# A change to a kernel

A Trainium2 kernel in raw Bass. Each change is traced through the code before it is run; then its result is given, and at the end why.

## The inputs

From the reference program:

~~~python
kernel_name = 'mk_dlrm_tower_d1_rec_r8_5de726'
~~~

The reference program's inputs, by name, type and shape:

~~~text
dense_ctx: float32 [1024, 16]
ids: int32 [1024, 32]
tbl_0: float32 [125000, 64]
tbl_1: float32 [125000, 64]
tbl_2: float32 [12500, 64]
tbl_3: float32 [1250, 64]
tbl_4: float32 [1000, 64]
tbl_5: float32 [1000, 64]
tbl_6: float32 [12500, 64]
tbl_7: float32 [1000, 64]
tbl_8: float32 [1250, 64]
tbl_9: float32 [1250, 64]
tbl_10: float32 [125000, 64]
tbl_11: float32 [12500, 64]
tbl_12: float32 [1250, 64]
tbl_13: float32 [1000, 64]
tbl_14: float32 [12500, 64]
tbl_15: float32 [1250, 64]
tbl_16: float32 [1250, 64]
tbl_17: float32 [1250, 64]
tbl_18: float32 [1000, 64]
tbl_19: float32 [1250, 64]
tbl_20: float32 [1250, 64]
tbl_21: float32 [1250, 64]
tbl_22: float32 [1250, 64]
tbl_23: float32 [1000, 64]
tbl_24: float32 [1000, 64]
tbl_25: float32 [1000, 64]
tbl_26: float32 [1250, 64]
tbl_27: float32 [12500, 64]
tbl_28: float32 [12500, 64]
tbl_29: float32 [1250, 64]
tbl_30: float32 [12500, 64]
tbl_31: float32 [1250, 64]
W_top1: float32 [512, 512]
b_top1: float32 [512]
W_top2: float32 [512, 256]
b_top2: float32 [256]
W_top3: float32 [256, 1]
L0_rec_kernel: float32 [64, 496, 64]
~~~

## The kernel

This version passes the check below. Lines that stand in the diff are not repeated here, as marked.

~~~python
from contextlib import ExitStack
import numpy as np
import concourse.bass as bass
from concourse import mybir
F32 = mybir.dt.float32
F32R = mybir.dt.float32r
I32 = mybir.dt.int32
ALU = mybir.AluOpType
ACT = mybir.ActivationFunctionType
P = 128
BATCH, FIELDS, EMBED, DENSE = 1024, 32, 64, 16
HIDDEN1, HIDDEN2 = 512, 256
HALVES = 2
HB = BATCH // HALVES
SUBS = HB // P
TILES = BATCH // P
COUPLES = FIELDS // 2
BLOCKS = [(j, m) for j in range(1, FIELDS) for m in range((j + 1) // 2)]
# ... lines 19 to 60 stand in the diff
        def sb(name, shape, dt=F32):
            return ctx.enter_context(nc.sbuf_tensor(name, shape, dt))
        def pb(name, shape):
            return ctx.enter_context(nc.psum_tensor(name, shape, F32))
        def sem(name):
            return ctx.enter_context(nc.semaphore(name))
        ids_sb = sb("ids_sb", [P, TILES, FIELDS], I32)
        ident_sb = sb("ident_sb", [P, P])
        sel_sb = sb("sel_sb", [P, GROUP_QUADS, 32])
        b1_sb = sb("b1_sb", [P, MT1])
        b2_sb = sb("b2_sb", [P, MT2])
        w1_sb = sb("w1_sb", [P, GROUPS, HIDDEN1])
        w2_sb = sb("w2_sb", [P, MT1, HIDDEN2])
        w3_sb = sb("w3_sb", [P, MT2])
        gathered = sb("gathered", [P, G_RING, SUBS, P])
        k_raw = sb("k_raw", [P, K_RING, CHUNK_QUADS, QUAD * P])
        k_hi = sb("k_hi", [P, S_RING, QUAD * P], F32R)
# ... lines 78 to 92 stand in the diff
        couple_gathered = [sem(f"couple_gathered{i}") for i in range(G_RING)]
# ... lines 94 to 165 stand in the diff
                    for t in range(SUBS):
                        f = 2 * m + s
                        pool.indirect_dma_start(
# ... lines 169 to 367 stand in the diff
            selector[s * EMBED:(s + 1) * EMBED, n, 2 * n + s] = 1.0
    dense = get["dense_ctx"].reshape(P, TILES, DENSE).transpose(2, 1, 0).reshape(DENSE, BATCH)
    arrays = {
        "ids": get["ids"],
        "dense_rows": dense,
        "k_blocks": k_blocks.reshape(EMBED, -1),
        "w1": get["W_top1"][order.ravel()],
        "b1": get["b_top1"].reshape(MT1, P).T,
        "w2": get["W_top2"],
        "b2": get["b_top2"].reshape(MT2, P).T,
        "w3": get["W_top3"].reshape(MT2, P).T,
        "ident": np.eye(P, dtype=np.float32),
        "selector": selector.reshape(P, -1),
    }
    arrays |= {f"tbl_{f}": get[f"tbl_{f}"] for f in range(FIELDS)}
    arrays = {f"in_{name}": np.ascontiguousarray(a) for name, a in arrays.items()}
    nc = bacc.Bacc("TRN2", target_bir_lowering=False, num_devices=1)
    aps = {name[3:]: nc.dram_tensor(name, a.shape, mybir.dt.from_np(a.dtype), kind="ExternalInput").ap()
           for name, a in arrays.items()}
    y = nc.dram_tensor("out_y", (BATCH, 1), F32, kind="ExternalOutput").ap()
    tables = [aps.pop(f"tbl_{f}") for f in range(FIELDS)]
    interaction_tower(nc, tables=tables, y=y, **aps)
    r = run_bass_kernel_spmd(nc, [arrays], core_ids=[0])
    return r.results[0]["out_y"]
~~~

## The check

Each version is built for the chip and then run in the instruction-level simulator with its race detector on. The run must end, and the outputs must be finite and agree with the reference within bounds. A version can fail by a data race, a semaphore race, a deadlock, NaN or inf, wrong values, a read of memory that it has not written, or a refusal by the build. The simulator fills memory that was never written with NaN and refuses most reads of bytes that still belong to an earlier tile.

## Change 1, to the kernel above

~~~diff
--- before.py
+++ after.py
@@ -19,42 +19,70 @@
 NBLK = len(BLOCKS)
 QUAD = 4
 QUADS = NBLK // QUAD
-DUOS = NBLK // 2
 GROUP_QUADS = P // (2 * QUAD)
 GROUPS = QUADS // GROUP_QUADS
+MT1, MT2 = HIDDEN1 // P, HIDDEN2 // P
+K_RING, S_RING, E_RING, G_RING, Y_RING, B_RING = 3, 6, 4, 8, 4, 5
+LOAD_AHEAD, HI_AHEAD, LO_AHEAD = 8, 3, 2
 CHUNK_QUADS = 4
-CHUNKS = QUADS // CHUNK_QUADS
-MT1, MT2 = HIDDEN1 // P, HIDDEN2 // P
-K_RING, S_RING, E_RING, G_RING, Y_RING = 3, 6, 3, 8, 4
-HI_AHEAD, LO_AHEAD = 3, 2
+SHARED_COUPLES = 10
+SHARED_FROM = SHARED_COUPLES ** 2 // QUAD
+PASSES = [(h, q) for h in range(HALVES) for q in range(SHARED_FROM)]
+ALONE = len(PASSES)
+PASSES += [(h, q) for q in range(SHARED_FROM, QUADS) for h in range(HALVES)]
+NPASS = len(PASSES)
+def split_of(x):
+    return x if x < ALONE else ALONE + (x - ALONE) // HALVES
+SPLITS = [q for x, (h, q) in enumerate(PASSES) if x < ALONE or h == 0]
+FIRST_PASS = [next(x for x in range(NPASS) if split_of(x) == s) for s in range(len(SPLITS))]
+LAST_PASS = [max(x for x in range(NPASS) if split_of(x) == s) for s in range(len(SPLITS))]
+LOADS = [(first, min(CHUNK_QUADS, end - first))
+         for start, end in ((0, SHARED_FROM), (SHARED_FROM, ALONE), (ALONE, len(SPLITS)))
+         for first in range(start, end, CHUNK_QUADS)]
+LOAD_OF = [(n, s - first) for n, (first, count) in enumerate(LOADS) for s in range(first, first + count)]
+ORDER = [(h, m) for h in range(HALVES) for m in range(SHARED_COUPLES)]
+ORDER += [(h, m) for m in range(SHARED_COUPLES, COUPLES) for h in range(HALVES)]
+NCOUPLE = len(ORDER)
+def used_by(n):
+    h, m = ORDER[n]
+    blocks = [QUAD * x + c for x, (ph, q) in enumerate(PASSES) if ph == h
+              for c in range(QUAD) if BLOCKS[QUAD * q + c][0] // 2 == m]
+    return blocks[0] // QUAD, blocks[-1] // QUAD, blocks[-1] + 1
+USED_BY = [used_by(n) for n in range(NCOUPLE)]
+DIRECT = 6
+COUPLE_AHEAD, COUPLE_AHEAD_B = 3, 4
+def couple_pass(n):
+    ahead = 0 if n < DIRECT else COUPLE_AHEAD_B if n < 2 * SHARED_COUPLES else COUPLE_AHEAD
+    at = max(USED_BY[n][0] - ahead, 0)
+    return max(at, USED_BY[n - E_RING][1]) if n >= E_RING else at
+COUPLES_AT = [[n for n in range(NCOUPLE) if couple_pass(n) == x] for x in range(NPASS)]
+def moved_count(n):
+    return sum(k >= DIRECT for k in range(n % E_RING, n + 1, E_RING))
+G0, G1, G2 = 20, 2.5, 60
+L1, L2, L3 = 30, 3, 90
+def gather_pass(n):
+    pace = int(G0 + G1 * (n - 2 * SHARED_COUPLES + 6)) if n >= 2 * SHARED_COUPLES - 6 else 0
+    return max(pace, couple_pass(n - G_RING) + 1 if n >= G_RING else 0)
+GATHERS_AT = [[n for n in range(NCOUPLE) if gather_pass(n) == x] for x in range(NPASS)]
+def lo_by_pool(s):
+    x = FIRST_PASS[s]
+    return x >= L3 or x >= L1 and s % L2 == 0
+def lo_count(s, pool):
+    return sum(lo_by_pool(k) == pool for k in range(s + 1))
+def splits_at(x, ahead):
+    return [s for s, first in enumerate(FIRST_PASS) if max(first - ahead, 0) == x]
+FILLED = [(x, h, q // GROUP_QUADS) for x, (h, q) in enumerate(PASSES) if q % GROUP_QUADS == GROUP_QUADS - 1]
+FILLED_INDEX = {(h, g): i for i, (_, h, g) in enumerate(FILLED)}
 def pair_index(i, j):
     return i * (2 * FIELDS - i - 1) // 2 + j - i - 1
-def z_row(q, s):
-    g, r = divmod(q, GROUP_QUADS * QUAD)
+def z_row(b, s):
+    g, r = divmod(b, GROUP_QUADS * QUAD)
     return g, 32 * (r % QUAD) + 2 * (r // QUAD) + s
-LONE = [q for q, (j, m) in enumerate(BLOCKS) if 2 * m + 1 == j]
-FIRST_BLOCK = [next(q for q, (j, _) in enumerate(BLOCKS) if j // 2 == m) for m in range(COUPLES)]
-END_BLOCK = FIRST_BLOCK[1:] + [NBLK]
-def couple_quad(h, m):
-    need = h * QUADS + FIRST_BLOCK[m] // QUAD
-    ahead = 0 if h == 0 and m < 6 else 2
-    return max(need - ahead, 0)
-COUPLES_AT = [[] for _ in range(HALVES * QUADS)]
-for _h in range(HALVES):
-    for _m in range(COUPLES):
-        COUPLES_AT[couple_quad(_h, _m)].append((_h, _m))
-def lo_by_pool(q):
-    h, n = divmod(q, QUADS)
-    return n >= 26 and n % 2 == 0 if h == 0 else n >= 24
-def lo_count(q, pool):
-    return sum(lo_by_pool(n) == pool for n in range(q + 1))
-def gather_quad(n):
-    return couple_quad(*divmod(n - G_RING, COUPLES)) + 1 if n >= G_RING else 0
-GATHERS_AT = [[n for n in range(HALVES * COUPLES) if gather_quad(n) == q] for q in range(HALVES * QUADS)]
-HEAD_AT = {QUADS + 3 + n: ("l1", n) for n in range(MT1)}
-HEAD_AT |= {QUADS + 3 + MT1 + 2 + n: ("l2", n) for n in range(MT2)}
-HEAD_AT[QUADS + 3 + MT1 + 2 + MT2 + 2] = ("l3", 0)
-HEAD_STEPS = MT1 + MT2 + 1
+LONE = [b for b, (j, m) in enumerate(BLOCKS) if 2 * m + 1 == j]
+PIECES = [("l1", h, n) for h in range(HALVES) for n in range(MT1)]
+PIECES += [("l2", h, n) for h in range(HALVES) for n in range(MT2)]
+PIECES += [("l3", h, 0) for h in range(HALVES)]
+PIECE = {piece: i for i, piece in enumerate(PIECES)}
 def interaction_tower(nc, ids, tables, dense_rows, k_blocks, w1, b1, w2, b2, w3, ident, selector, y):
     ctx = ExitStack()
     with ctx:
@@ -78,15 +106,18 @@
         k_lo = sb("k_lo", [P, S_RING, QUAD * P], F32R)
         emb = sb("emb", [P, HALVES, COUPLES, HB])
         split = sb("split", [P, E_RING, 2, HB], F32R)
-        prod = sb("prod", [P, Y_RING, 2 * HB])
-        z_sb = sb("z_sb", [P, GROUPS, HB])
-        h1_sb = sb("h1_sb", [P, MT1, HB])
-        h2_sb = sb("h2_sb", [P, MT2, HB])
-        y_sb = sb("y_sb", [P, TILES])
-        bil = [pb(f"bil{i}", [P, 2 * HB]) for i in range(2)]
-        z_ps = [pb(f"z_ps{i}", [P, HB]) for i in range(2)]
+        couple_hi = sb("couple_hi", [P, 2, HB], F32R)
+        couple_lo = sb("couple_lo", [P, 2, HB], F32R)
+        prod = sb("prod", [P, Y_RING, 2, HB])
+        z_sb = sb("z_sb", [P, HALVES, GROUPS, HB])
+        y_sb = sb("y_sb", [P, HALVES, SUBS])
+        h1_sb = prod[:, :, :, :].rearrange("p (h a) b n -> p h (a b) n", h=HALVES)
+        h2_sb = k_raw[:, 0, :, :].rearrange("p (h t) n -> p h t n", h=HALVES)
+        bil = pb("bil", [P, B_RING, HB])
+        z_ps = [pb(f"z_ps{h}", [P, HB]) for h in range(HALVES)]
         couple_ps = pb("couple_ps", [P, HB])
-        head_ps = pb("head_ps", [P, HB])
+        l1_banks = [bil[:, i, :] for i in range(B_RING)] + [couple_ps[:, :], z_ps[0][:, :], z_ps[1][:, :]]
+        head_banks = l1_banks + l1_banks[:len(PIECES) - len(l1_banks)]
         ids_loaded = sem("ids_loaded")
         consts_loaded = sem("consts_loaded")
         head_loaded = sem("head_loaded")
@@ -94,72 +125,87 @@
         k_loaded = [sem(f"k_loaded{i}") for i in range(K_RING)]
         couple_transposed = sem("couple_transposed")
         emb_kept = sem("emb_kept")
+        emb_hi = sem("emb_hi")
         emb_lo = sem("emb_lo")
+        emb_moved = [sem(f"emb_moved{i}") for i in range(E_RING)]
         k_hi_ready = sem("k_hi_ready")
         k_lo_by_dve = sem("k_lo_by_dve")
         k_lo_by_pool = sem("k_lo_by_pool")
         block_done = sem("block_done")
         duo_multiplied = sem("duo_multiplied")
-        quad_reduced = sem("quad_reduced")
+        pass_reduced = sem("pass_reduced")
         z_copied = sem("z_copied")
-        dense_placed = [sem(f"dense_placed{g}") for g in range(GROUPS)]
+        dense_placed = [sem(f"dense_placed{i}") for i in range(len(FILLED))]
         head_done = sem("head_done")
         head_kept = sem("head_kept")
         y_stored = sem("y_stored")
-        def rows_placed(h, g):
-            return 16 * (h + 1) * sum(z_row(q, 1)[0] == g for q in LONE)
-        def wait_lo(engine, q):
-            if lo_by_pool(q):
-                engine.wait_ge(k_lo_by_pool, lo_count(q, True))
+        def wait_lo(engine, s):
+            if lo_by_pool(s):
+                engine.wait_ge(k_lo_by_pool, lo_count(s, True))
             else:
-                engine.wait_ge(k_lo_by_dve, lo_count(q, False))
+                engine.wait_ge(k_lo_by_dve, lo_count(s, False))
         block = ctx.enter_context(nc.Block())
         @block.sync
         def _(sp):
             sp.dma_start(ids_sb[:, :, :], ids.rearrange("(p t) f -> p t f", p=P)).then_inc(ids_loaded, 16)
-            def load_chunk(n):
+            def load_weights(n):
                 if n >= K_RING:
-                    last = (n - K_RING + 1) * CHUNK_QUADS - 1
+                    last = sum(LOADS[n - K_RING]) - 1
                     sp.wait_ge(k_hi_ready, last + 1)
                     sp.wait_ge(k_lo_by_dve, lo_count(last, False))
                     if lo_count(last, True):
                         sp.wait_ge(k_lo_by_pool, lo_count(last, True))
-                c = n % CHUNKS
-                src = k_blocks[:, c * CHUNK_QUADS * QUAD * P:(c + 1) * CHUNK_QUADS * QUAD * P]
+                first, count = LOADS[n]
+                width = QUAD * P
+                src = k_blocks[:, SPLITS[first] * width:(SPLITS[first] + count) * width]
                 for d in range(2):
-                    dst = k_raw[d * EMBED:(d + 1) * EMBED, n % K_RING, :, :].rearrange("p q n -> p (q n)")
+                    dst = k_raw[d * EMBED:(d + 1) * EMBED, n % K_RING, 0:count, :].rearrange("p q n -> p (q n)")
                     sp.dma_start(dst, src).then_inc(k_loaded[n % K_RING], 16)
-            def place_dense(group):
-                h, g = divmod(group, GROUPS)
-                sp.wait_ge(z_copied, group + 1)
-                for f, q in enumerate(LONE):
-                    zg, row = z_row(q, 1)
+            def move_lo(n):
+                sp.wait_ge(emb_lo, n + 1)
+                sp.dma_start(split[EMBED:P, n % E_RING, 0, :].bitcast(F32), couple_lo[0:EMBED, n % 2, :].bitcast(F32))\
+                  .then_inc(emb_moved[n % E_RING], 16)
+                sp.dma_start(split[0:EMBED, n % E_RING, 1, :].bitcast(F32), couple_lo[EMBED:P, n % 2, :].bitcast(F32))\
+                  .then_inc(emb_moved[n % E_RING], 16)
+            def place_dense(i):
+                _, h, g = FILLED[i]
+                sp.wait_ge(z_copied, i + 1)
+                for f, b in enumerate(LONE):
+                    zg, row = z_row(b, 1)
                     if zg == g:
-                        sp.dma_start(z_sb[row:row + 1, g, :], dense_rows[f:f + 1, h * HB:(h + 1) * HB])\
-                          .then_inc(dense_placed[g], 16)
-            load_chunk(0)
+                        sp.dma_start(z_sb[row:row + 1, h, g, :], dense_rows[f:f + 1, h * HB:(h + 1) * HB])\
+                          .then_inc(dense_placed[i], 16)
+            load_weights(0)
             sp.dma_start(ident_sb[:, :], ident).then_inc(consts_loaded, 16)
             sp.dma_start(sel_sb[:, :, :], selector.rearrange("p (k c) -> p k c", c=32)).then_inc(consts_loaded, 16)
-            load_chunk(1)
-            load_chunk(2)
+            load_weights(1)
+            load_weights(2)
             sp.dma_start(w1_sb[:, :, :], w1.rearrange("(g p) n -> p g n", p=P)).then_inc(head_loaded, 16)
             sp.dma_start(w2_sb[:, :, :], w2.rearrange("(g p) n -> p g n", p=P)).then_inc(head_loaded, 16)
             sp.dma_start(w3_sb[:, :], w3).then_inc(head_loaded, 16)
             sp.dma_start(b1_sb[:, :], b1).then_inc(head_loaded, 16)
             sp.dma_start(b2_sb[:, :], b2).then_inc(head_loaded, 16)
-            for n in range(K_RING, HALVES * CHUNKS):
-                group, left = divmod(n - 3, GROUP_QUADS // CHUNK_QUADS)
-                if left == 0 and group >= 1:
-                    place_dense(group - 1)
-                load_chunk(n)
-            place_dense(HALVES * GROUPS - 1)
-            sp.wait_ge(head_kept, HALVES * HEAD_STEPS)
-            sp.dma_start(y.rearrange("(p t) o -> p (t o)", p=P), y_sb[:, :]).then_inc(y_stored, 16)
+            for x in range(NPASS):
+                for n in COUPLES_AT[x]:
+                    if n >= DIRECT:
+                        move_lo(n)
+                for i, (last, _, _) in enumerate(FILLED):
+                    if last + 2 == x:
+                        place_dense(i)
+                for n, (first, _) in enumerate(LOADS):
+                    if n >= K_RING and FIRST_PASS[first] - LOAD_AHEAD == x:
+                        load_weights(n)
+            for i, (last, _, _) in enumerate(FILLED):
+                if last + 2 >= NPASS:
+                    place_dense(i)
+            sp.wait_ge(head_kept, len(PIECES))
+            sp.dma_start(y.rearrange("(p t) o -> p (t o)", p=P), y_sb[:, :, :].rearrange("p h t -> p (h t)"))\
+              .then_inc(y_stored, 16)
             sp.wait_ge(y_stored, 16)
         @block.gpsimd
         def _(pool):
             def gather_couple(n):
-                h, m = divmod(n, COUPLES)
+                h, m = ORDER[n]
                 if n >= G_RING:
                     pool.wait_ge(couple_transposed, n - G_RING + 1)
                 for s in range(2):
@@ -169,199 +215,216 @@
                             gathered[:, n % G_RING, t, s * EMBED:(s + 1) * EMBED], None, tables[f],
                             bass.IndirectOffsetOnAxis(ap=ids_sb[:, h * SUBS + t, f:f + 1], axis=0),
                         ).then_inc(couple_gathered[n % G_RING], 16)
-            def split_lo(q):
-                chunk = q // CHUNK_QUADS
-                pool.wait_ge(k_hi_ready, q + 1)
-                pool.tensor_tensor(k_lo[:, q % S_RING, :], k_raw[:, chunk % K_RING, q % CHUNK_QUADS, :],
-                                   k_hi[:, q % S_RING, :].bitcast(F32), ALU.subtract).then_inc(k_lo_by_pool, 1)
+            def split_lo(s):
+                load, at = LOAD_OF[s]
+                pool.wait_ge(k_hi_ready, s + 1)
+                pool.tensor_tensor(k_lo[:, s % S_RING, :], k_raw[:, load % K_RING, at, :],
+                                   k_hi[:, s % S_RING, :].bitcast(F32), ALU.subtract).then_inc(k_lo_by_pool, 1)
             pool.wait_ge(ids_loaded, 16)
-            for q in range(HALVES * QUADS):
-                for n in GATHERS_AT[q]:
+            for x in range(NPASS):
+                for n in GATHERS_AT[x]:
                     gather_couple(n)
-                if q + LO_AHEAD < HALVES * QUADS and lo_by_pool(q + LO_AHEAD):
-                    split_lo(q + LO_AHEAD)
+                for s in splits_at(x, LO_AHEAD):
+                    if lo_by_pool(s):
+                        split_lo(s)
         @block.scalar
         def _(act):
-            def split_hi(q):
-                chunk = q // CHUNK_QUADS
-                act.wait_ge(k_loaded[chunk % K_RING], 32 * (chunk // K_RING + 1))
-                if q >= S_RING:
-                    act.wait_ge(block_done, QUAD * (q - S_RING + 1))
-                act.activation(k_hi[:, q % S_RING, :], k_raw[:, chunk % K_RING, q % CHUNK_QUADS, :], ACT.Copy)\
+            def split_hi(s):
+                load, at = LOAD_OF[s]
+                act.wait_ge(k_loaded[load % K_RING], 32 * (load // K_RING + 1))
+                if s >= S_RING:
+                    act.wait_ge(block_done, QUAD * (LAST_PASS[s - S_RING] + 1))
+                act.activation(k_hi[:, s % S_RING, :], k_raw[:, load % K_RING, at, :], ACT.Copy)\
                    .then_inc(k_hi_ready, 1)
-            def keep_couple(h, m):
-                n = h * COUPLES + m
+            def keep_couple(n):
+                h, m = ORDER[n]
                 act.wait_ge(couple_transposed, n + 1)
                 if n >= E_RING:
-                    ph, pm = divmod(n - E_RING, COUPLES)
-                    act.wait_ge(block_done, ph * NBLK + END_BLOCK[pm])
-                act.activation(emb[:, h, m, :], couple_ps[:, :], ACT.Copy)
-                if m > 0:
-                    act.activation(split[0:EMBED, n % E_RING, 0, :], couple_ps[0:EMBED, :], ACT.Copy)
-                act.activation(split[EMBED:P, n % E_RING, 1, :], couple_ps[EMBED:P, :], ACT.Copy).then_inc(emb_kept, 1)
-            def copy_z(group):
-                act.wait_ge(quad_reduced, (group + 1) * GROUP_QUADS)
-                if group >= GROUPS:
-                    act.wait_ge(head_done, (group // GROUPS - 1) * HEAD_STEPS + MT1)
-                act.activation(z_sb[:, group % GROUPS, :], z_ps[group % 2][:, :], ACT.Copy).then_inc(z_copied, 1)
-            def keep_head(h, kind, n, bank):
-                step = {"l1": n, "l2": MT1 + n, "l3": MT1 + MT2}[kind]
-                act.wait_ge(head_done, h * HEAD_STEPS + step + 1)
-                if kind == "l1":
-                    act.activation(h1_sb[:, n, :], bank, ACT.Relu, bias=b1_sb[:, n:n + 1]).then_inc(head_kept, 1)
-                elif kind == "l2":
-                    act.activation(h2_sb[:, n, :], bank, ACT.Relu, bias=b2_sb[:, n:n + 1]).then_inc(head_kept, 1)
+                    act.wait_ge(block_done, USED_BY[n - E_RING][2])
+                if n < DIRECT:
+                    act.activation(emb[:, h, m, :], couple_ps[:, :], ACT.Copy).then_inc(emb_kept, 1)
                 else:
-                    act.activation(y_sb[:, h * SUBS:(h + 1) * SUBS], bank[:, 0:SUBS], ACT.Copy).then_inc(head_kept, 1)
+                    act.activation(emb[:, h, m, :], couple_ps[:, :], ACT.Copy)
+                    act.wait_ge(emb_lo, n - 1)
+                    act.activation(couple_hi[:, n % 2, :], couple_ps[:, :], ACT.Copy).then_inc(emb_kept, 1)
+                act.activation(split[0:EMBED, n % E_RING, 0, :], couple_ps[0:EMBED, :], ACT.Copy)
+                act.activation(split[EMBED:P, n % E_RING, 1, :], couple_ps[EMBED:P, :], ACT.Copy).then_inc(emb_hi, 1)
+            def copy_z(i):
+                last, h, g = FILLED[i]
+                act.wait_ge(pass_reduced, last + 1)
+                act.activation(z_sb[:, h, g, :], z_ps[h][:, :], ACT.Copy).then_inc(z_copied, 1)
+            for x in range(NPASS):
+                for s in splits_at(x, HI_AHEAD):
+                    if x == 0:
+                        split_hi(s)
+                for n in COUPLES_AT[x]:
+                    keep_couple(n)
+                for s in splits_at(x, HI_AHEAD):
+                    if x > 0:
+                        split_hi(s)
+                for i, (last, _, _) in enumerate(FILLED):
+                    if last + 1 == x:
+                        copy_z(i)
+            for i, (last, _, _) in enumerate(FILLED):
+                if last + 1 >= NPASS:
+                    copy_z(i)
             act.wait_ge(head_loaded, 16 * 5)
-            for q in range(HI_AHEAD):
-                split_hi(q)
-            for q in range(HALVES * QUADS):
-                for h, m in COUPLES_AT[q]:
-                    keep_couple(h, m)
-                if q + HI_AHEAD < HALVES * QUADS:
-                    split_hi(q + HI_AHEAD)
-                if q and q % GROUP_QUADS == 0:
-                    copy_z(q // GROUP_QUADS - 1)
-                if q in HEAD_AT:
-                    keep_head(0, *HEAD_AT[q], head_ps[:, :])
-            copy_z(HALVES * GROUPS - 1)
-            for n in range(MT1):
-                keep_head(HALVES - 1, "l1", n, bil[n // 2][:, n % 2 * HB:(n % 2 + 1) * HB])
-            for n in range(MT2):
-                keep_head(HALVES - 1, "l2", n, z_ps[n][:, :])
-            keep_head(HALVES - 1, "l3", 0, head_ps[:, :])
+            for i, (layer, h, n) in enumerate(PIECES):
+                act.wait_ge(head_done, i + 1)
+                if layer == "l1":
+                    out = act.activation(h1_sb[:, h, n, :], head_banks[i], ACT.Relu, bias=b1_sb[:, n:n + 1])
+                elif layer == "l2":
+                    out = act.activation(h2_sb[:, h, n, :], head_banks[i], ACT.Relu, bias=b2_sb[:, n:n + 1])
+                else:
+                    out = act.activation(y_sb[:, h, :], head_banks[i][:, 0:SUBS], ACT.Copy)
+                out.then_inc(head_kept, 1)
         @block.vector
         def _(dve):
-            def split_lo(q):
-                chunk = q // CHUNK_QUADS
-                dve.wait_ge(k_hi_ready, q + 1)
-                dve.tensor_tensor(k_lo[:, q % S_RING, :], k_raw[:, chunk % K_RING, q % CHUNK_QUADS, :],
-                                  k_hi[:, q % S_RING, :].bitcast(F32), ALU.subtract).then_inc(k_lo_by_dve, 1)
-            def split_couple(h, m):
-                n = h * COUPLES + m
-                dve.wait_ge(emb_kept, n + 1)
-                if m > 0:
-                    dve.tensor_tensor(split[EMBED:P, n % E_RING, 0, :], emb[0:EMBED, h, m, :],
-                                      split[0:EMBED, n % E_RING, 0, :].bitcast(F32), ALU.subtract)
+            def split_lo(s):
+                load, at = LOAD_OF[s]
+                dve.wait_ge(k_hi_ready, s + 1)
+                dve.tensor_tensor(k_lo[:, s % S_RING, :], k_raw[:, load % K_RING, at, :],
+                                  k_hi[:, s % S_RING, :].bitcast(F32), ALU.subtract).then_inc(k_lo_by_dve, 1)
+            def split_couple(n):
+                h, m = ORDER[n]
+                dve.wait_ge(emb_hi, n + 1)
+                dve.tensor_tensor(split[EMBED:P, n % E_RING, 0, :], emb[0:EMBED, h, m, :],
+                                  split[0:EMBED, n % E_RING, 0, :].bitcast(F32), ALU.subtract)
                 dve.tensor_tensor(split[0:EMBED, n % E_RING, 1, :], emb[EMBED:P, h, m, :],
                                   split[EMBED:P, n % E_RING, 1, :].bitcast(F32), ALU.subtract).then_inc(emb_lo, 1)
+            def split_couple_for_dma(n):
+                h, m = ORDER[n]
+                dve.wait_ge(emb_kept, n + 1)
+                if moved_count(n - 2):
+                    dve.wait_ge(emb_moved[(n - 2) % E_RING], 32 * moved_count(n - 2))
+                dve.tensor_tensor(couple_lo[:, n % 2, :], emb[:, h, m, :],
+                                  couple_hi[:, n % 2, :].bitcast(F32), ALU.subtract).then_inc(emb_lo, 1)
             def multiply(d):
-                h, first = divmod(2 * d, NBLK)
-                ma, mb = BLOCKS[first][1], BLOCKS[first + 1][1]
+                h, q = PASSES[d // 2]
+                (ja, ma), (jb, mb) = BLOCKS[QUAD * q + d % 2 * 2:QUAD * q + d % 2 * 2 + 2]
+                bank = 2 * d % B_RING
                 dve.wait_ge(block_done, 2 * d + 2)
                 if d >= Y_RING:
-                    dve.wait_ge(quad_reduced, (d - Y_RING) // 2 + 1)
-                dve.wait_ge(emb_kept, h * COUPLES + max(BLOCKS[first][0], BLOCKS[first + 1][0]) // 2 + 1)
-                out = prod[:, d % Y_RING, :]
-                if mb > ma:
-                    dve.tensor_tensor(out.rearrange("p (b n) -> p b n", b=2),
-                                      bil[d % 2][:, :].rearrange("p (b n) -> p b n", b=2),
-                                      emb[:, h, ma:mb + 1:mb - ma, :], ALU.mult).then_inc(duo_multiplied, 1)
+                    dve.wait_ge(pass_reduced, (d - Y_RING) // 2 + 1)
+                dve.wait_ge(emb_kept, ORDER.index((h, jb // 2)) + 1)
+                out = prod[:, d % Y_RING, :, :]
+                if mb > ma and bank + 1 < B_RING:
+                    dve.tensor_tensor(out, bil[:, bank:bank + 2, :], emb[:, h, ma:mb + 1:mb - ma, :], ALU.mult)\
+                       .then_inc(duo_multiplied, 1)
                 else:
-                    dve.tensor_tensor(out[:, 0:HB], bil[d % 2][:, 0:HB], emb[:, h, ma, :], ALU.mult)
-                    dve.tensor_tensor(out[:, HB:2 * HB], bil[d % 2][:, HB:2 * HB], emb[:, h, mb, :], ALU.mult)\
+                    dve.tensor_tensor(out[:, 0, :], bil[:, bank, :], emb[:, h, ma, :], ALU.mult)
+                    dve.tensor_tensor(out[:, 1, :], bil[:, (bank + 1) % B_RING, :], emb[:, h, mb, :], ALU.mult)\
                        .then_inc(duo_multiplied, 1)
-            for q in range(LO_AHEAD):
-                split_lo(q)
-            for q in range(HALVES * QUADS):
-                for h, m in COUPLES_AT[q]:
-                    split_couple(h, m)
-                multiply(2 * q)
-                if q + LO_AHEAD < HALVES * QUADS and not lo_by_pool(q + LO_AHEAD):
-                    split_lo(q + LO_AHEAD)
-                multiply(2 * q + 1)
+            for x in range(NPASS):
+                for s in splits_at(x, LO_AHEAD):
+                    if x == 0 and not lo_by_pool(s):
+                        split_lo(s)
+                for n in COUPLES_AT[x]:
+                    if n < DIRECT:
+                        split_couple(n)
+                multiply(2 * x)
+                for s in splits_at(x, LO_AHEAD):
+                    if x > 0 and not lo_by_pool(s):
+                        split_lo(s)
+                multiply(2 * x + 1)
+                for n in COUPLES_AT[x]:
+                    if n >= DIRECT:
+                        split_couple_for_dma(n)
         @block.tensor
         def _(pe):
-            def transpose_couple(h, m):
-                n = h * COUPLES + m
+            def transpose_couple(n):
                 pe.wait_ge(couple_gathered[n % G_RING], 16 * 2 * SUBS * (n // G_RING + 1))
                 if n:
-                    pe.wait_ge(emb_kept, n)
+                    pe.wait_ge(emb_hi, n)
                 for t in range(SUBS):
                     last = pe.transpose(couple_ps[:, t * P:(t + 1) * P], gathered[:, n % G_RING, t, :], ident_sb[:, :])
                 last.then_inc(couple_transposed, 1)
-            def bilinear(b):
-                h, q = divmod(b, NBLK)
-                j, _ = BLOCKS[q]
-                n = h * COUPLES + j // 2
-                quad, at = divmod(b, QUAD)
-                if at == 0:
-                    wait_lo(pe, quad)
-                if q == 0 or BLOCKS[q - 1][0] // 2 != j // 2:
+            def wait_moving(n):
+                if n < DIRECT:
                     pe.wait_ge(emb_lo, n + 1)
-                if b % 2 == 0 and b >= 4:
-                    pe.wait_ge(duo_multiplied, b // 2 - 1)
-                out = bil[b // 2 % 2][:, b % 2 * HB:(b % 2 + 1) * HB]
+                else:
+                    pe.wait_ge(emb_hi, n + 1)
+                    pe.wait_ge(emb_moved[n % E_RING], 32 * moved_count(n))
+            def bilinear(x, c):
+                h, q = PASSES[x]
+                s, b = split_of(x), QUAD * x + c
+                j, _ = BLOCKS[QUAD * q + c]
+                n = ORDER.index((h, j // 2))
+                if c == 0:
+                    wait_lo(pe, s)
+                if c == 0 or BLOCKS[QUAD * q + c - 1][0] // 2 != j // 2:
+                    wait_moving(n)
+                if b >= B_RING:
+                    pe.wait_ge(duo_multiplied, (b - B_RING) // 2 + 1)
                 moving = split[:, n % E_RING, j % 2, :]
-                cols = slice(at * P, (at + 1) * P)
-                pe.matmul(out, k_hi[:, quad % S_RING, cols], moving, start=True, stop=False)
-                pe.matmul(out, k_lo[:, quad % S_RING, cols], moving, start=False, stop=True).then_inc(block_done, 1)
-            def reduce_quad(q):
+                cols = slice(c * P, (c + 1) * P)
+                pe.matmul(bil[:, b % B_RING, :], k_hi[:, s % S_RING, cols], moving, start=True, stop=False)
+                pe.matmul(bil[:, b % B_RING, :], k_lo[:, s % S_RING, cols], moving, start=False, stop=True)\
+                  .then_inc(block_done, 1)
+            def reduce_pass(x):
+                h, q = PASSES[x]
                 group, k = divmod(q, GROUP_QUADS)
-                pe.wait_ge(duo_multiplied, 2 * q + 2)
-                if k == 0 and group >= 2:
-                    pe.wait_ge(z_copied, group - 1)
+                pe.wait_ge(duo_multiplied, 2 * x + 2)
+                if k == 0 and group:
+                    pe.wait_ge(z_copied, FILLED_INDEX[h, group - 1] + 1)
                 for c in range(QUAD):
-                    d = 2 * q + c // 2
-                    last = pe.matmul(z_ps[group % 2][32 * c:32 * (c + 1), :], sel_sb[:, k, :],
-                                     prod[:, d % Y_RING, c % 2 * HB:(c % 2 + 1) * HB],
+                    last = pe.matmul(z_ps[h][32 * c:32 * (c + 1), :], sel_sb[:, k, :],
+                                     prod[:, (2 * x + c // 2) % Y_RING, c % 2, :],
                                      start=k == 0, stop=k == GROUP_QUADS - 1, tile_position=(0, 32 * c))
-                last.then_inc(quad_reduced, 1)
-            def head(h, kind, n, bank):
-                before = h * HEAD_STEPS
-                if kind == "l1":
-                    if h == 0:
-                        pe.wait_ge(head_kept, before + n)
-                    for g in range(GROUPS):
-                        pe.wait_ge(z_copied, h * GROUPS + g + 1)
-                        pe.wait_ge(dense_placed[g], rows_placed(h, g))
-                        last = pe.matmul(bank, w1_sb[:, g, n * P:(n + 1) * P], z_sb[:, g, :],
-                                         start=g == 0, stop=g == GROUPS - 1)
-                elif kind == "l2":
-                    pe.wait_ge(head_kept, before + MT1 + (n if h == 0 else 0))
+                last.then_inc(pass_reduced, 1)
+            pe.wait_ge(consts_loaded, 32)
+            for x in range(NPASS):
+                for n in COUPLES_AT[x]:
+                    transpose_couple(n)
+                for c in range(QUAD):
+                    bilinear(x, c)
+                if x:
+                    reduce_pass(x - 1)
+            reduce_pass(NPASS - 1)
+            pe.wait_ge(duo_multiplied, 2 * NPASS)
+            pe.wait_ge(emb_hi, NCOUPLE)
+            pe.wait_ge(head_loaded, 16 * 5)
+            for h in range(HALVES):
+                for g in range(GROUPS):
+                    i = FILLED_INDEX[h, g]
+                    pe.wait_ge(z_copied, len(FILLED) if h else i + 1)
+                    pe.wait_ge(dense_placed[i], 16 * sum(z_row(b, 1)[0] == g for b in LONE))
+                    for n in range(MT1):
+                        last = pe.matmul(head_banks[PIECE["l1", h, n]], w1_sb[:, g, n * P:(n + 1) * P],
+                                         z_sb[:, h, g, :], start=g == 0, stop=g == GROUPS - 1)
+                        if g == GROUPS - 1:
+                            last.then_inc(head_done, 1)
+            for h in range(HALVES):
+                for n in range(MT2):
+                    i = PIECE["l2", h, n]
                     for g in range(MT1):
-                        last = pe.matmul(bank, w2_sb[:, g, n * P:(n + 1) * P], h1_sb[:, g, :],
+                        pe.wait_ge(head_kept, max(PIECE["l1", h, g], i - len(l1_banks)) + 1)
+                        last = pe.matmul(head_banks[i], w2_sb[:, g, n * P:(n + 1) * P], h1_sb[:, h, g, :],
                                          start=g == 0, stop=g == MT1 - 1)
-                else:
-                    pe.wait_ge(head_kept, before + MT1 + MT2)
-                    for t in range(SUBS):
-                        for g in range(MT2):
-                            last = pe.matmul(bank[:, t:t + 1], h2_sb[:, g, t * P:(t + 1) * P], w3_sb[:, g:g + 1],
-                                             start=g == 0, stop=g == MT2 - 1)
+                    last.then_inc(head_done, 1)
+            for h in range(HALVES):
+                i = PIECE["l3", h, 0]
+                pe.wait_ge(head_kept, PIECE["l2", h, MT2 - 1] + 1)
+                for t in range(SUBS):
+                    for g in range(MT2):
+                        last = pe.matmul(head_banks[i][:, t:t + 1], h2_sb[:, h, g, t * P:(t + 1) * P],
+                                         w3_sb[:, g:g + 1], start=g == 0, stop=g == MT2 - 1)
                 last.then_inc(head_done, 1)
-            pe.wait_ge(consts_loaded, 32)
-            for q in range(HALVES * QUADS):
-                for h, m in COUPLES_AT[q]:
-                    transpose_couple(h, m)
-                for b in range(QUAD * q, QUAD * (q + 1)):
-                    bilinear(b)
-                if q:
-                    reduce_quad(q - 1)
-                if q in HEAD_AT:
-                    head(0, *HEAD_AT[q], head_ps[:, :])
-            reduce_quad(HALVES * QUADS - 1)
-            pe.wait_ge(duo_multiplied, HALVES * DUOS)
-            for n in range(MT1):
-                head(HALVES - 1, "l1", n, bil[n // 2][:, n % 2 * HB:(n % 2 + 1) * HB])
-            for n in range(MT2):
-                head(HALVES - 1, "l2", n, z_ps[n][:, :])
-            head(HALVES - 1, "l3", 0, head_ps[:, :])
 def kernel(**inputs):
     import concourse.bacc as bacc
     from concourse.bass_utils import run_bass_kernel_spmd
     get = {k: np.asarray(v) for k, v in inputs.items()}
     k = get["L0_rec_kernel"]
     k_blocks = np.zeros((EMBED, NBLK, 2, EMBED), k.dtype)
-    for q, (j, m) in enumerate(BLOCKS):
+    for b, (j, m) in enumerate(BLOCKS):
         for s in range(2):
             if 2 * m + s < j:
-                k_blocks[:, q, s] = k[:, pair_index(2 * m + s, j)]
+                k_blocks[:, b, s] = k[:, pair_index(2 * m + s, j)]
     order = np.zeros((GROUPS, P), np.int64)
-    for q, (j, m) in enumerate(BLOCKS):
+    for b, (j, m) in enumerate(BLOCKS):
         for s in range(2):
             i = 2 * m + s
-            order[z_row(q, s)] = pair_index(i, j) if i < j else FIELDS * (FIELDS - 1) // 2 + LONE.index(q)
+            order[z_row(b, s)] = pair_index(i, j) if i < j else FIELDS * (FIELDS - 1) // 2 + LONE.index(b)
     selector = np.zeros((P, GROUP_QUADS, 32), np.float32)
     for n in range(GROUP_QUADS):
         for s in range(2):
~~~

### Trace

1. The hunks in order.
 - Constants: DUOS and CHUNKS go. PASSES, split_of, SPLITS, LOADS, ORDER, USED_BY, couple_pass, gather_pass, FILLED and PIECES come in. E_RING goes 3 to 4, and B_RING=5.
 - Buffers: couple_hi/couple_lo are new. z_sb gets a half axis. h1_sb aliases prod and h2_sb aliases k_raw slot 0. bil becomes 5 banks, z_ps 2, couple_ps 1, and head_ps goes.
 - Semaphores: emb_hi, emb_moved[4] and pass_reduced are new, and there is one dense_placed per filled group.
 - sync: load_weights, move_lo, place_dense and the y store, driven by pass.
 - gpsimd: gathers follow ORDER, and split_lo follows split index.
 - scalar: split_hi, keep_couple(n) with emb_kept and emb_hi, copy_z(i), and the head at the end.
 - vector: split_couple for n<6, split_couple_for_dma otherwise, and multiply with wrapping banks.
 - tensor: transpose_couple(n), wait_moving, bilinear(x, c), reduce_pass, and a batched head.
 - host: index renames only.

2. Constants. Couple m holds j=2m and j=2m+1, with m + (m+1) blocks (couple 0 has one), so it starts at block m². NBLK=256, QUADS=64, GROUP_QUADS=16, GROUPS=4. SHARED_FROM=100//4=25, ALONE=50, NPASS=50+78=128, and SPLITS has 50+39=89 entries. LOADS has 7+7+10=24 entries. Each load stays inside one segment, so the contiguous `src` matches SPLITS.

3. Space. SBUF bytes per partition: the constants and weights (ids, ident, sel, biases, w1, w2, w3) come to 15904. Then gathered 16384, k_raw 24576, k_hi and k_lo 24576, emb 65536, split 16384, couple_hi and couple_lo 8192, prod 16384, z_sb 16384, y_sb 32. The total is 204352 against about 212992 usable, so it fits. PSUM: 5+2+1 = 8 banks of 2 KiB, exactly full.

4. The aliases. `h1_sb` regroups the whole of prod, 4 slots × 2 × 512, as 2 × 4 × 512. `h2_sb` regroups k_raw slot 0, 4 × 512, as 2 × 2 × 512. Both shapes multiply out.

5. First trips, weights. At x=0, splits_at(0, 3) gives s=0..3 for ACT and splits_at(0, 2) gives s=0..2 for DVE. ACT waits k_loaded[0]≥32, which two DMAs of 16 deliver. DVE waits k_hi_ready≥s+1. PE waits k_lo_by_dve≥1 for pass 0. Nothing is missing here.

6. Are the five bil banks reused safely? Block b waits `duo_multiplied ≥ (b - B_RING) // 2 + 1`. Block 5 waits 1, and duo 0 read banks 0 and 1. Block 9 waits 3, and duo 2 read bank 4 and bank 0. Every overwritten block lies in a finished duo, and the wrapping duo uses two instructions with the increment on the later one. PE and DVE are kept off one bank.

7. When does each couple run? `couple_pass` uses ahead=0 for n<6 and COUPLE_AHEAD_B=4 for 6≤n<20. First and last passes in half 0:
 - m=0: 0..0; m=1: 0..0; m=2 (blocks 4..8): 1..2; m=3 (9..15): 2..3
 - m=4 (16..24): 4..6; m=5 (25..35): 6..8; m=6 (36..48): 9..12

 So couple_pass(0..4) = 0, 0, 1, 2, 4. Couple 5: at=6, and USED_BY[1][1]=0, giving 6. Couple 6: at=9-4=5, and USED_BY[2][1]=2, giving 5.

8. Couple 6 thus lands in COUPLES_AT[5] and couple 5 in COUPLES_AT[6]. Does any line restore the numeric order? Each engine runs `for n in COUPLES_AT[x]` inside an ascending x loop, so all of them take 6 before 5. Nothing sorts across passes; `max` looks only at n-E_RING.

9. Do the waits tolerate this inversion? They are plain counts that assume ascending n.
 - PE, pass 5: transpose_couple(6) waits couple_gathered[6]≥128, which holds once the gathers land (gather_pass(6)=0). It then runs `pe.wait_ge(emb_hi, n)`, that is emb_hi≥6.
 - emb_hi is incremented only at the end of keep_couple. Before pass 5, ACT has kept couples 0..4, so emb_hi=5.
 - ACT, pass 5: keep_couple(6) first runs `act.wait_ge(couple_transposed, n + 1)`, that is ≥7. PE has raised couple_transposed to 5.

10. Can either side move? PE needs the sixth emb_hi, which only ACT's next keep_couple gives. ACT needs seven transposes and has five. Couple 5's transpose stands behind transpose_couple(6) in PE program order, and keep_couple(5) stands behind keep_couple(6) on ACT. Couple 6's transpose alone would not let ACT pass either, since the count would then be 6, not 7. The cycle closes with no dependence on timing.

11. Do the other engines release it? SP at x=5 runs move_lo(6), waiting emb_lo≥7, while DVE has given 5. DVE reaches multiply(10), which waits block_done≥22; PE stopped after 5 passes with 20. Past its first wait, for `ids_loaded`, Pool's code only waits for couple_transposed or k_hi_ready. None of them increments emb_hi or couple_transposed.

12. Is pass 5 reached cleanly? Couple 4 reuses split slot 0 after `block_done ≥ USED_BY[0][2]` = 1, so the old moving operand is finished. PE writes couple_ps for couple 4 only after emb_hi≥4, which covers both the emb and split reads of it. DVE's split_couple waits for emb_hi, whose increment sits on ACT's last write of the couple. ACT's FIFO is strict, and the emb copy is issued ahead of it. multiply waits emb_kept for the couple of j; m never exceeds that couple. No unordered access shows up before the stop.

13. Later places, briefly. Couple 7 gets pass 8, couple 8 pass 12, couple 9 pass 16, and couples 10 and 11 pass 21; these ascend. The inversion at 5/6 stands alone among them. In the tail, PE waits duo_multiplied≥256 and emb_hi≥32 before overwriting the bil and couple banks. The head is not reached in any case.

14. Weighing. The space sums close and the early ring waits close. The one finding is certain on every schedule: at pass 5 PE waits emb_hi≥6 with 5 available while ACT waits couple_transposed≥7 with 5 available. The forecast is a deadlock in the first half, before any output is written.

Verdict before the run: it deadlocks (chance of passing: 3 in 100).

### Result

The version deadlocked.

~~~text
DeadlockException: Deadlock detected!
simulate(): machine quiescent with 13 timeline(s) still parked — deadlock:
  Core 0: PE waits for ACT, ACT waits for PE.
  Core 0: PE is stuck at I-3074 (Matmult, kernel.py:340): emb_hi (Sem116) is 5 and must be >= 6. ACT I-1192 (Activation, kernel.py:251) would add 1, but comes 4 instructions after I-1187, where ACT is stuck; 26 more instructions would add to it.
  Core 0: ACT is stuck at I-1187 (EventSemaphore, just before kernel.py:247): couple_transposed (Sem114) is 5 and must be >= 7. PE I-3077 (Matmult, kernel.py:340) would add 1, but comes 3 instructions after I-3074, where PE is stuck; 26 more instructions would add to it.
  Core 0: PL is stuck at I-606 (RegisterMove, just before kernel.py:214): couple_transposed (Sem114) is 5 and must be >= 6. PE I-3077 (Matmult, kernel.py:340) would add 1, but comes 3 instructions after I-3074, where PE is stuck; 26 more instructions would add to it.
  Core 0: DVE is stuck at I-1734 (EventSemaphore, just before kernel.py:312): block_done (Sem125) is 20 and must be >= 22. PE I-3082 (Matmult, kernel.py:362) would add 1, but comes 6 instructions after I-3074, where PE is stuck; 491 more instructions would ad
~~~

## Trying a fix

Steps 8 to 10 found this fault. `couple_pass` puts couple 6 in pass 5 and couple 5 in pass 6, so PE waits for `emb_hi` 6 with 5 given, and ACT waits for `couple_transposed` 7 with 5 given. As long as the waits count the couples in order, a repair has to keep the passes of successive couples from descending.

~~~diff
--- before.py
+++ after.py
@@ -54,5 +54,5 @@
 def couple_pass(n):
     ahead = 0 if n < DIRECT else COUPLE_AHEAD_B if n < 2 * SHARED_COUPLES else COUPLE_AHEAD
-    at = max(USED_BY[n][0] - ahead, 0)
+    at = max(USED_BY[n][0] - ahead, couple_pass(n - 1) if n else 0)
     return max(at, USED_BY[n - E_RING][1]) if n >= E_RING else at
 COUPLES_AT = [[n for n in range(NCOUPLE) if couple_pass(n) == x] for x in range(NPASS)]
~~~

Only couple 6 moves: pass 6 now holds couples 5 and 6 in that order on every engine. Couple 6 is first used in pass 9, its slot was last read in pass 2, and `act.wait_ge(emb_lo, n - 1)` asks for 5, already given. Couples 7 to 31 keep ascending passes, and gather passes do not change. Space is untouched. The remaining risk is a fault in the later passes or the head, which the deadlock had hidden; the recounted waits there close. Chance of passing: 88 in 100.

The patched version passed the check.

The run confirms that the couple order was the fault and that the later passes and the head pass the check; the patched version was not run on a chip. The patch cures it, giving up one pass of lookahead for couple 6. By count, `COUPLE_AHEAD_B = 3` would also keep the passes from descending, with less lookahead for most of couples 7 to 19; it was not run. "on every engine" is false: Pool follows `GATHERS_AT`, and SP moves couple 6 only.

## Why change 1 failed

The deciding rule comes from the code: counting waits need the couples in numeric order on PE, ACT and DVE. Before the change `couple_quad` used ahead 0 up to couple 5 and 2 after it, which gave quads 6 and 7 to couples 5 and 6, so the order held. A chip would hang too, because PE and ACT take their semaphore waits in program order, and each missing increment stands behind the other engine's wait.

The trace in hindsight. The forecast was right, and steps 7 to 10 decided it; step 11's values for DVE also match the message. Step 8 goes too far in one point: it says that each engine runs `for n in COUPLES_AT[x]` and takes 6 before 5. Pool loops over `GATHERS_AT` and gathers couple 5 before couple 6, and SP moves only couples from 6 on. PE, ACT and DVE do take 6 before 5, so the forecast stands. Step 13 printed passes only up to couple 11, and claimed only that the inversion at 5/6 stands alone among them; computing the remaining couples shows no other inversion. The failing version's result settles the early ring waits only as far as pass 5. Its head and aliases were not reached; they ran in the patched version, which passed.

To carry over. When a change computes each item's schedule slot with a lookahead that differs by range, compute the slots on both sides of each range boundary and check that they never decrease if the waits count items in order.
